# A change to a kernel

A Trainium2 kernel in Tile for eight cores. Each change is traced through the code before it is run; then its result is given, and at the end why.

## The inputs

From the reference program:

~~~python
kernel_name = 'mk_vit_tower_postln_d1_tok_img256_r4_fcc871'
~~~

The reference program's inputs, by name, type and shape, before any split over the cores:

~~~text
x: bfloat16 [8, 64, 128, 64]
L0_tok_W: bfloat16 [64, 1152]
L0_attn_Q: bfloat16 [8, 64, 64]
L0_attn_E: bfloat16 [8, 64, 64]
L0_ffn_Wr: bfloat16 [64, 8]
L0_ffn_br: bfloat16 [8]
L0_ffn_W1: bfloat16 [8, 64, 64]
L0_ffn_b1: bfloat16 [8, 64]
L0_ffn_g1: bfloat16 [8, 64]
L0_ffn_be1: bfloat16 [8, 64]
L0_ffn_m1: bfloat16 [8, 64]
L0_ffn_v1: bfloat16 [8, 64]
L0_ffn_W2: bfloat16 [8, 64, 64]
L0_ffn_b2: bfloat16 [8, 64]
L0_ffn_g2: bfloat16 [8, 64]
L0_ffn_be2: bfloat16 [8, 64]
L0_ffn_m2: bfloat16 [8, 64]
L0_ffn_v2: bfloat16 [8, 64]
L0_ffn_Wo: bfloat16 [8, 64, 64]
L0_ffn_bo: bfloat16 [8, 64]
~~~

## The kernel

This version passes the check below. Lines that stand in the diff are not repeated here, as marked.

~~~python
import ml_dtypes
import numpy as np
from concourse import bass, mybir
BF = mybir.dt.bfloat16
F32 = mybir.dt.float32
AF = mybir.ActivationFunctionType
OP = mybir.AluOpType
AX = mybir.AxisListType
LN_EPS = 1e-5
BN_EPS = 1e-3
def input_shard_spec():
# ... lines 12 to 345 stand in the diff
                OP.mult,
            )
            ev2 = T([128, 8, 256], name=f"ev2_{hf}")
            with tc.collective(replica_groups=G, shared_outs=[ev2[:]], sems=1, stream=f"out{hf}") as cc:
                (recv,) = cc.sems
                cc.remote_dma_broadcast_einops(ev2[:], o[:], remote_sem=recv, repeat="R p f -> S p R f")
                cc.wait_inc(recv, 16, acquire=[ev2[:]])
            for b in range(4):
                eng = nc.sync if b % 2 == 0 else nc.scalar
                eng.dma_start(out=ov[hf, b], in_=ev2[b * 32 : b * 32 + 32, :, :])
~~~

## The check

Each version is built for the chip and then run in the instruction-level simulator with its race detector on. The run must end, and the outputs must be finite and agree with the reference within bounds. A version can fail by a data race, a semaphore race, a deadlock, NaN or inf, wrong values, a read of memory that it has not written, or a refusal by the build. The simulator fills memory that was never written with NaN and refuses most reads of bytes that still belong to an earlier tile. Tile gives a tile its slot at its first write; tiles of one tag take their slots in the order in which the code first writes them, while other ready work may be reordered; a deadlock over slots is found when the kernel is built. The race detector takes semaphore waits and drains, with what follows from them, as order. Queue order serves between TensorE's matmuls and transposes, except in the row-tile case below; on another engine it does not order a compute instruction's write after an earlier compute instruction's read, whatever the distance. It also counts as data races, when nothing orders them, two engines on one PSUM bank and 32-partition quadrant, reads included; two matmuls from different row tiles of one tiling mode into one bank and quadrant; and two Pool instructions in which different Q7 cores both read or both write the same 16 partitions, the cores being counted from each operand's start partition. A wait on an engine's compute instruction covers its earlier compute instructions. Most reads of SBUF or PSUM bytes last written under another tensor's name are refused, padding included.

## Change 1, to the kernel above

~~~diff
--- before.py
+++ after.py
@@ -12,334 +12,413 @@
     return {"x": (None, None, None, ("core_a", "core_b", "hbm"))}
 def _consts():
     eye = np.eye(128)
+    e64 = np.eye(64)
     half = np.arange(128) // 64
     same = (half[:, None] == half[None, :]).astype(np.float64)
-    cen = eye - same / 64
-    ones = same / 64
+    cen64 = e64 - 1.0 / 64
+    f = np.concatenate([np.arange(9), np.arange(1, 8)])
+    p = np.arange(16)
+    ang = 2 * np.pi * f[:, None] * p[None, :] / 16
+    dft = np.where(np.arange(16)[:, None] < 9, np.cos(ang), -np.sin(ang)) / 4
+    d8 = np.zeros((128, 128))
+    for k in range(16):
+        for ob in range(8):
+            for a in range(2):
+                for q in range(8):
+                    d8[k * 8 + ob, ob * 16 + q * 2 + a] = dft[k, a * 8 + q]
+    ii = np.concatenate([e64, e64], axis=0)
+    c1 = np.concatenate([d8, ii, ii, eye], axis=1)
     u = np.arange(128) % 64
     mask = (u[:, None] <= np.arange(64)[None, :]).astype(np.float64)
     em = np.zeros((128, 4, 8))
     for g in range(4):
         em[:64, g, 2 * g] = 1
         em[64:, g, 2 * g + 1] = 1
-    big = np.concatenate([eye, cen, ones, mask, em.reshape(128, 32)], axis=1)
+    c2 = np.concatenate([mask, np.concatenate([cen64, cen64], 0) / 2, same * (np.eye(128) * 0 + 1) / 64, np.concatenate([cen64, cen64], 0), em.reshape(128, 32)], axis=1)
     sel8 = np.zeros((8, 4, 128))
-    sel4 = np.zeros((8, 4, 128))
     for g in range(4):
         sel8[2 * g, g, :64] = 1
         sel8[2 * g + 1, g, 64:] = 1
-        sel4[g, g, :] = 1
-    small = np.concatenate([sel8.reshape(8, 512), sel4.reshape(8, 512), np.full((8, 128), 8.0)], axis=1)
-    f = np.arange(9)[:, None]
-    p = np.arange(16)[None, :]
-    ang = 2 * np.pi * f * p / 16
-    dft = np.concatenate([np.cos(ang), -np.sin(ang)], axis=0) / 4
+    c3 = np.concatenate([sel8.reshape(8, 512), np.full((8, 128), 8.0)], axis=1)
     lt = np.zeros((8, 128, 8))
     for pid in range(8):
         lt[pid, :, :pid] = 1
     b = lambda a: np.ascontiguousarray(a.astype(ml_dtypes.bfloat16))
-    return b(big), b(small), b(dft), np.ascontiguousarray(lt.astype(np.float32))
+    return b(c1), b(c2), b(c3), b(lt)
 def kernel(tc, ins, outs):
     nc = tc.nc
     out = outs[0]
     G = [list(range(8))]
-    big_np, small_np, dft_np, lt_np = _consts()
-    big_d = nc.inline_tensor(big_np, name="c_big")
-    small_d = nc.inline_tensor(small_np, name="c_small")
-    dft_d = nc.inline_tensor(dft_np, name="c_dft")
+    c1_np, c2_np, c3_np, lt_np = _consts()
+    c1_d = nc.inline_tensor(c1_np, name="c_one")
+    c2_d = nc.inline_tensor(c2_np, name="c_two")
+    c3_d = nc.inline_tensor(c3_np, name="c_three")
     lt_d = nc.inline_tensor(lt_np, name="c_lt")
-    pid = nc.sync.partition_id()
-    with tc.sbuf_pool(name="sb", bufs=1) as sb, tc.psum_pool(name="ps", bufs=8) as pp:
+    with (
+        tc.sbuf_pool(name="sb", bufs=1) as sb,
+        tc.psum_pool(name="ps", bufs=8) as pp,
+        tc.manual_schedule(engines={mybir.EngineType.PE}),
+    ):
         cnt = [0]
         def T(shape, dt=BF, name=None):
             return sb.tile(shape, dt, name=name)
         def P(shape=(128, 512), dt=F32):
             cnt[0] += 1
             return pp.tile(list(shape), dt, name=f"ps{cnt[0]}", tag="ps")
-        mm = nc.tensor.matmul
-        w18 = T([18, 64, 2, 64], name="w18")
-        w_in = ins["L0_tok_W"].rearrange("o (k c) -> k o c", k=18)
-        nc.sync.dma_start(out=w18[:, :, 0, :], in_=w_in)
-        nc.scalar.dma_start(out=w18[:, :, 1, :], in_=w_in)
-        dft = T([18, 16], name="dft")
-        nc.scalar.dma_start(out=dft[:], in_=dft_d[:, :])
+        def mm(o, lhsT, rhs, start=True, stop=True, skip=False):
+            return nc.tensor.matmul(o, lhsT=lhsT, rhs=rhs, start=start, stop=stop, skip_group_check=skip)
+        def flat(ap):
+            n = len(ap.shape) - 1
+            names = " ".join("abcdef"[:n])
+            return ap.rearrange(f"p {names} -> p ({names})")
+        v, s, gps = nc.vector, nc.scalar, nc.gpsimd
+        H = [slice(0, 64), slice(64, 128)]
+        w16 = T([128, 8, 2, 64], name="w16")
+        W = ins["L0_tok_W"]
+        for eng, lo, kk, p0 in ((nc.sync, 0, 9, 0), (nc.scalar, 640, 7, 72)):
+            for k in range(0, 1):
+                src = W[:, lo : lo + kk * 64].rearrange("(ob oo) (k c) -> k ob oo c", ob=8, k=kk)
+                dst = w16[p0 : p0 + kk * 8, :, 0, :]
+                eng.dma_start(out=dst.rearrange("(k ob) oo c -> k ob oo c", k=kk), in_=src)
+        c1 = T([128, 384], name="c1")
+        nc.sync.dma_start(out=c1[:], in_=c1_d[:, :])
+        d8, ii, dup, ident = c1[:, 0:128], c1[:, 128:192], c1[:, 128:256], c1[:, 256:384]
         xs = T([128, 4, 136, 8], name="xs")
-        xr = ins["x"].rearrange("(b h) c t v -> (h c) b (t v)", h=2) if False else None
         xin = ins["x"].rearrange("(b h) c t v -> b (h c) (t v)", h=2)
         for b4 in range(4):
-            eng = nc.sync if b4 % 2 == 0 else nc.scalar
-            eng.dma_start(out=xs[:, b4, 0:128, :].rearrange("p t v -> p (t v)"), in_=xin[b4])
-        big = T([128, 480], name="big")
-        nc.sync.dma_start(out=big[:], in_=big_d[:, :])
-        ident, cen, ones = big[:, 0:128], big[:, 128:256], big[:, 256:384]
-        mask = big[:, 384:448]
-        emask = big[:, 448:480].rearrange("p (g e) -> p g e", g=4)
-        lt = T([128, 8], F32, name="lt")
+            eng = nc.scalar if b4 % 2 == 0 else nc.sync
+            eng.dma_start(out=flat(xs[:, b4, 0:128, :]), in_=xin[b4])
+        qd = T([128, 8, 64], name="qd")
+        q_in = ins["L0_attn_Q"].rearrange("h i j -> i h j")
+        nc.sync.dma_start(out=qd[H[0]], in_=q_in)
+        nc.sync.dma_start(out=qd[H[1]], in_=q_in)
+        e_n = T([64, 8, 2, 64], name="e_n")
+        nc.sync.dma_start(out=e_n[:, :, 0, :], in_=ins["L0_attn_E"].rearrange("h i j -> i h j"))
+        c2 = T([128, 352], name="c2")
+        nc.sync.dma_start(out=c2[:], in_=c2_d[:, :])
+        mask, cen_h, ones, cen2 = c2[:, 0:64], c2[:, 64:128], c2[:, 128:256], c2[:, 256:320]
+        emask = c2[:, 320:352].rearrange("p (g e) -> p g e", g=4)
+        lt = T([128, 8], name="lt")
+        pid = nc.sync.partition_id()
         nc.sync.dma_start(out=lt[:], in_=lt_d[bass.ds(pid, 1), :, :].rearrange("o p r -> (o p) r"))
-        qb = T([128, 8, 128], name="qb")
-        e_n = T([64, 8, 2, 64], name="e_n")
-        eb = T([128, 8, 128], name="eb")
+        w1s = T([128, 8, 64], name="w1s")
+        w1_in = ins["L0_ffn_W1"].rearrange("e d h -> d e h")
+        nc.sync.dma_start(out=w1s[H[0]], in_=w1_in)
+        nc.sync.dma_start(out=w1s[H[1]], in_=w1_in)
         w2b = T([128, 4, 128], name="w2b")
-        wb = T([128, 16, 128], name="wb")
-        for t in (wb, qb, eb, w2b):
-            nc.gpsimd.memset(t[:], 0.0)
-        q_in = ins["L0_attn_Q"].rearrange("h i j -> i h j")
-        nc.sync.dma_start(out=qb[0:64, :, 0:64], in_=q_in)
-        nc.scalar.dma_start(out=qb[64:128, :, 64:128], in_=q_in)
-        e_in = ins["L0_attn_E"].rearrange("h i j -> i h j")
-        nc.sync.dma_start(out=e_n[:, :, 0, :], in_=e_in)
-        nc.scalar.dma_start(out=e_n[:, :, 1, :], in_=e_in)
+        w2_in = ins["L0_ffn_W2"].rearrange("(g e) h k -> e h g k", e=2)
+        wo = T([128, 4, 64], name="wo")
         names = ["b1", "g1", "be1", "m1", "v1", "b2", "g2", "be2", "m2", "v2"]
         vec = T([40, 128], name="vec")
         for i, n in enumerate(names):
-            nc.gpsimd.dma_start(out=vec[4 * i : 4 * i + 4, :], in_=ins["L0_ffn_" + n].rearrange("(g e) h -> g (e h)", g=4))
-        w1s = T([128, 8, 64], name="w1s")
-        w1_in = ins["L0_ffn_W1"].rearrange("e d h -> d e h")
-        nc.sync.dma_start(out=w1s[0:64], in_=w1_in)
-        nc.scalar.dma_start(out=w1s[64:128], in_=w1_in)
-        w2_in = ins["L0_ffn_W2"].rearrange("(g e) h k -> e h g k", e=2)
-        nc.sync.dma_start(out=w2b[0:64, :, 0:64], in_=w2_in[0])
-        nc.scalar.dma_start(out=w2b[64:128, :, 64:128], in_=w2_in[1])
-        wo = T([128, 4, 64], name="wo")
-        nc.sync.dma_start(out=wo[:], in_=ins["L0_ffn_Wo"].rearrange("(g e) k d -> (e k) g d", e=2))
+            gps.dma_start(out=vec[4 * i : 4 * i + 4, :], in_=ins["L0_ffn_" + n].rearrange("(g e) h -> g (e h)", g=4))
         wr = T([128, 8], name="wr")
-        nc.gpsimd.dma_start(out=wr[0:64, :], in_=ins["L0_ffn_Wr"][:, :])
-        nc.gpsimd.dma_start(out=wr[64:128, :], in_=ins["L0_ffn_Wr"][:, :])
+        gps.dma_start(out=wr[H[0], :], in_=ins["L0_ffn_Wr"][:, :])
+        gps.dma_start(out=wr[H[1], :], in_=ins["L0_ffn_Wr"][:, :])
         br = T([1, 8], name="br")
-        nc.gpsimd.dma_start(out=br[:], in_=ins["L0_ffn_br"].rearrange("(o e) -> o e", o=1))
+        gps.dma_start(out=br[:], in_=ins["L0_ffn_br"].rearrange("(o e) -> o e", o=1))
         bo = T([8, 64], name="bo")
-        nc.gpsimd.dma_start(out=bo[:], in_=ins["L0_ffn_bo"][:, :])
-        small = T([8, 1152], name="small")
-        nc.gpsimd.dma_start(out=small[:], in_=small_d[:, :])
-        sel8 = small[:, 0:512].rearrange("p (g m) -> p g m", g=4)
-        eights = small[0:1, 1024:1152]
+        gps.dma_start(out=bo[:], in_=ins["L0_ffn_bo"][:, :])
+        c3 = T([8, 640], name="c3")
+        gps.dma_start(out=c3[:], in_=c3_d[:, :])
+        sel8 = c3[:, 0:512].rearrange("p (g m) -> p g m", g=4)
+        eights = c3[0:1, 512:640]
+        s.preload_act_table_set("natural_log_exp_and_others")
+        warm = T([128, 512], name="warm")
+        v.memset(warm[:], 0.0)
         eps_ln = T([128, 1], F32, name="eps_ln")
         eps_bn = T([128, 1], F32, name="eps_bn")
-        nc.vector.memset(eps_ln[:], LN_EPS)
-        nc.vector.memset(eps_bn[:], BN_EPS)
-        stb = T([128, 8, 128], name="stb")
-        gb0 = T([128, 4, 128], name="gb0")
-        nc.vector.memset(stb[:], 0.0)
-        nc.vector.memset(gb0[:], 0.0)
+        v.memset(eps_ln[:], LN_EPS)
+        v.memset(eps_bn[:], BN_EPS)
+        g0b = T([128, 4, 2, 128], name="g0b")
+        v.memset(g0b[:], 0.0)
+        mblk = T([128, 4, 128], name="mblk")
+        v.memset(mblk[:], 0.0)
+        v.memset(w2b[:], 0.0)
+        nc.sync.dma_start(out=w2b[H[0], :, 0:64], in_=w2_in[0])
+        nc.sync.dma_start(out=w2b[H[1], :, 64:128], in_=w2_in[1])
+        nc.sync.dma_start(out=wo[:], in_=ins["L0_ffn_Wo"].rearrange("(g e) k d -> (e k) g d", e=2))
+        wps = P()
+        for i in range(5):
+            mm(wps[:], warm[:, 0:128], warm[:])
+        wt2 = T([128, 16, 8, 8], name="wt2")
+        v.tensor_copy(w16[:, :, 1, :], w16[:, :, 0, :])
         for ib in range(2):
-            wp = P()
-            for o in range(32):
-                src = w18[:, ib * 32 + o].rearrange("k d c -> k (d c)")
-                mm(wp[:, o * 16 : o * 16 + 16], lhsT=src, rhs=dft[:], start=True, stop=True)
-            wv = wp[:].rearrange("c (o p) -> c p o", o=32)
-            nc.vector.tensor_copy(wb[0:64, :, ib * 32 : ib * 32 + 32], wv[0:64])
-            nc.scalar.copy(wb[64:128, :, 64 + ib * 32 : 64 + ib * 32 + 32], wv[64:128])
-        ht = T([128, 4, 128], name="ht")
+            wp = P((128, 4, 128))
+            for o in range(4):
+                mm(wp[:, o, :], flat(w16[:, ib * 4 + o]), d8)
+            dst = wt2[:, :, :, ib * 4 : ib * 4 + 4]
+            src = wp[:].rearrange("c oo (ob qa) -> c qa ob oo", ob=8)
+            if ib == 0:
+                v.tensor_copy(dst, src)
+            else:
+                s.copy(dst, src)
+        for i in range(3):
+            mm(wps[:], warm[:, 0:128], warm[:])
+        zs = T([128, 2, 4, 128], name="zs")
+        sn = T([128, 4, 2, 64], name="sn")
         for b4 in range(4):
-            nc.gpsimd.tensor_copy(xs[:, b4, 128:136, :], xs[:, b4, 127:128, :].to_broadcast([128, 8, 8]))
-            tk = P((128, 128))
-            for p in range(16):
-                rhs = xs[:, b4, p : p + 121 : 8, :]
-                mm(tk[:], lhsT=wb[:, p, :], rhs=rhs, start=p == 0, stop=p == 15)
-            tv = tk[:].rearrange("p (n v) -> p v n", n=16)
-            nc.scalar.copy(ht[:, b4, :].rearrange("p (v n) -> p v n", n=16), tv)
-            ts = tk[:].rearrange("p (n s v) -> p s v n", n=16, s=2)
-            for s in range(2):
-                x = b4 * 2 + s
-                nc.vector.tensor_copy(stb[0:64, x, 0:64].rearrange("p (v n) -> p v n", n=16), ts[0:64, s])
-                nc.vector.tensor_copy(stb[64:128, x, 64:128].rearrange("p (v n) -> p v n", n=16), ts[64:128, s])
-        snb = T([128, 8, 128], name="snb")
-        for i in range(2):
-            sp = P()
-            for k in range(4):
-                mm(sp[:, k * 128 : k * 128 + 128], lhsT=stb[:, i * 4 + k, :], rhs=ident, start=True, stop=True)
-            nc.scalar.copy(snb[:, i * 4 : i * 4 + 4, :].rearrange("p x j -> p (x j)"), sp[:])
+            v.tensor_copy(xs[:, b4, 128:136, :], xs[:, b4, 127:128, :].to_broadcast([128, 8, 8]))
+            zt = [P((128, 17, 8)) for _ in range(2)]
+            for q in range(8):
+                for hf in range(2):
+                    mm(zt[hf][:], wt2[H[hf], 2 * q : 2 * q + 2].rearrange("c a ob oo -> c (a ob oo)"), xs[H[hf], b4, q : q + 129 : 8, :], start=q == 0, stop=q == 7)
+            for hf in range(2):
+                for a in range(2):
+                    dst = zs[H[a], hf, b4, :].rearrange("p (v n) -> p v n", n=16)
+                    src = zt[hf][H[a], a : a + 16, :].rearrange("p n v -> p v n")
+                    (v.tensor_copy if hf == 0 else s.copy)(dst, src)
+            if b4 % 2 == 1:
+                sp = P((128, 2, 2, 64))
+                for bb in range(2):
+                    for hf in range(2):
+                        mm(sp[:, bb, hf, :], zs[:, hf, b4 - 1 + bb, :], ii)
+                (v.tensor_copy if b4 == 1 else s.copy)(flat(sn[:, b4 - 1 : b4 + 1]), flat(sp[:]))
+        st2 = T([128, 2, 512], name="st2")
+        for hf in range(2):
+            dp = P()
+            mm(dp[:], dup, flat(zs[:, hf]))
+            (v.tensor_copy if hf == 0 else s.copy)(st2[:, hf, :], dp[:])
+        gp = P((128, 4, 64))
+        for b4 in range(4):
+            for hf in range(2):
+                mm(gp[H[hf], b4, :], sn[:, b4, hf, :], sn[:, b4, hf, :])
         gc = T([128, 4, 64], name="gc")
-        g0b = T([128, 4, 128], name="g0b")
-        gp0 = P()
-        gp = P()
-        for b4 in range(4):
-            x = 2 * b4
-            mm(gp0[:, b4 * 128 : b4 * 128 + 128], lhsT=snb[:, x, :], rhs=snb[:, x, :], start=True, stop=True)
-        for b4 in range(4):
-            for s in range(2):
-                x = 2 * b4 + s
-                mm(gp[:, b4 * 128 : b4 * 128 + 128], lhsT=snb[:, x, :], rhs=snb[:, x, :], start=b4 == 0 and s == 0, stop=s == 1, skip_group_check=True)
-        gpv = gp[:].rearrange("p (b j) -> p b j", b=4)
-        nc.vector.tensor_copy(gc[0:64], gpv[0:64, :, 0:64])
-        nc.scalar.copy(gc[64:128], gpv[64:128, :, 64:128])
-        nc.vector.tensor_copy(g0b[:].rearrange("p b j -> p (b j)"), gp0[:])
+        v.tensor_copy(flat(gc[:]), flat(gp[:]))
+        v.tensor_copy(e_n[:, :, 1, :], e_n[:, :, 0, :])
+        ep = P()
+        for h in range(8):
+            mm(ep[:, h * 64 : h * 64 + 64], flat(e_n[:, h]), cen2[0:64, :])
+        evv = ep[:].rearrange("p (hp h2 i) -> p h2 hp i", h2=2, hp=4)
+        et = T([128, 2, 4, 64], name="et")
+        s.copy(et[:], evv)
+        epair = T([128, 4, 64], name="epair")
+        for h2 in range(2):
+            gps.tensor_copy(epair[H[h2]], et[H[h2], h2])
+        qtp = P((128, 4, 64))
+        for hp in range(4):
+            mm(qtp[:, hp, :], flat(qd[0:64, 2 * hp : 2 * hp + 2, :]), ident[0:64, 0:64])
+        qt = T([128, 4, 64], name="qt")
+        s.copy(flat(qt[:]), flat(qtp[:]))
+        qs = T([128, 4, 2, 512], name="qs")
+        def queries(hp):
+            for hf in range(2):
+                qp = P()
+                mm(qp[:], flat(qd[H[hf], 2 * hp : 2 * hp + 2, :]), st2[H[hf], hf, :])
+                s.copy(qs[:, hp, hf, :], qp[:])
+        queries(0)
+        queries(1)
+        ysb = T([128, 4, 2, 4, 64], name="ysb")
+        for bp in range(2):
+            yb = [P((128, 2, 4, 64)) for _ in range(2)]
+            for bb in range(2):
+                for hf in range(2):
+                    for h2 in range(2):
+                        mm(yb[hf][H[h2], bb], gc[H[hf], bp * 2 + bb, :], flat(et[H[hf], h2]))
+            for hf in range(2):
+                for bb in range(2):
+                    pass
+                dst = ysb[:, :, hf, bp * 2 : bp * 2 + 2, :].rearrange("p hp b i -> p b hp i")
+                (v.tensor_copy if hf == 0 else s.copy)(dst, yb[hf][:])
+        queries(2)
+        queries(3)
+        mp = P((128, 4, 64))
+        for hp in range(4):
+            for hf in range(2):
+                mm(mp[H[hf]], qt[:, hp, :], flat(ysb[:, hp, hf]), start=hp == 0, stop=hp == 3, skip=True)
+        mc = T([128, 256], name="mc")
+        v.tensor_copy(mc[:], flat(mp[:]))
         every = T([128, 8, 256], name="every")
         with tc.collective(replica_groups=G, shared_outs=[every[:]], sems=1, stream="gram") as cc:
             (recv,) = cc.sems
-            cc.remote_dma_broadcast_einops(every[:], gc[:].rearrange("p b j -> p (b j)"), remote_sem=recv, repeat="R p f -> S p R f")
+            cc.remote_dma_broadcast_einops(every[:], mc[:], remote_sem=recv, repeat="R p f -> S p R f")
             cc.wait_inc(recv, 16, acquire=[every[:]])
-        qs = T([128, 8, 512], name="qs")
-        for h in range(8):
-            qp = P()
-            mm(qp[:], lhsT=qb[:, h, :], rhs=ht[:].rearrange("p b t -> p (b t)"), start=True, stop=True)
-            if h % 2 == 0:
-                nc.scalar.copy(qs[:, h, :], qp[:])
-            else:
-                nc.vector.tensor_copy(qs[:, h, :], qp[:])
-        at = T([128, 8, 512], name="at")
-        for x in range(8):
-            ap_ = P()
-            mm(ap_[:], lhsT=stb[:, x, :], rhs=qs[:, :, x * 64 : x * 64 + 64], start=True, stop=True)
-            nc.vector.tensor_tensor(
-                at[:, x, :].rearrange("p (h t) -> p h t", h=8),
-                ap_[:].rearrange("p (h t) -> p h t", h=8),
-                mask.unsqueeze(1).to_broadcast([128, 8, 64]),
-                OP.mult,
-            )
-        ep = P()
-        for h in range(8):
-            mm(ep[:, h * 64 : h * 64 + 64], lhsT=e_n[:, h].rearrange("i d j -> i (d j)"), rhs=cen[0:64, 0:64], start=True, stop=True)
-        ev = ep[:].rearrange("p (h i) -> p h i", h=8)
-        nc.vector.tensor_copy(eb[0:64, :, 0:64], ev[0:64])
-        nc.scalar.copy(eb[64:128, :, 64:128], ev[64:128])
+        g0p = P((128, 4, 2, 64))
+        for b4 in range(4):
+            for hf in range(2):
+                for h2 in range(2):
+                    mm(g0p[H[h2], b4, hf, :], sn[0:64, b4, hf, :], sn[0:64, b4, hf, :])
+        for h2 in range(2):
+            v.tensor_copy(g0b[H[h2], :, :, h2 * 64 : h2 * 64 + 64], g0p[H[h2]])
+        at = T([128, 2, 2, 2, 512], name="at")
+        for hf in range(2):
+            for bp in range(2):
+                ab = [P((128, 2, 4, 64)) for _ in range(2)]
+                for bb in range(2):
+                    for sub in range(2):
+                        c0 = (bp * 2 + bb) * 128 + sub * 64
+                        for h2 in range(2):
+                            mm(ab[h2][H[sub], bb], st2[H[h2], hf, c0 : c0 + 64], qs[H[h2], :, hf, c0 : c0 + 64])
+                for h2 in range(2):
+                    v.tensor_tensor(
+                        at[:, hf, bp, h2, :].rearrange("p (x t) -> p x t", t=64),
+                        ab[h2][:].rearrange("p b h t -> p (b h) t"),
+                        mask.unsqueeze(1).to_broadcast([128, 8, 64]),
+                        OP.mult,
+                    )
         vt = T([128, 10, 4], F32, name="vt")
         vp = P((128, 40))
-        mm(vp[:], lhsT=vec[:], rhs=ident[0:40, 0:40], start=True, stop=True)
-        nc.vector.tensor_copy(vt[:].rearrange("p a g -> p (a g)"), vp[:])
-        lnv = T([128, 2, 4], F32, name="lnv")
+        mm(vp[:], vec[:], ident[0:40, 0:40])
+        s.copy(flat(vt[:]), vp[:])
         sv = T([128, 2, 4], F32, name="sv")
         tv_ = T([128, 2, 4], F32, name="tv_")
         for l in range(2):
-            B, Gm, Be, M, V = (vt[:, 5 * l + k, :] for k in range(5))
-            nc.scalar.activation(lnv[:, l, :], V, AF.Ln, bias=eps_bn[:])
-            nc.scalar.activation(sv[:, l, :], lnv[:, l, :], AF.Exp, scale=-0.5)
-            nc.gpsimd.tensor_mul(sv[:, l, :], sv[:, l, :], Gm)
-            nc.gpsimd.tensor_sub(tv_[:, l, :], B, M)
-            nc.gpsimd.tensor_mul(tv_[:, l, :], tv_[:, l, :], sv[:, l, :])
-            nc.gpsimd.tensor_add(tv_[:, l, :], tv_[:, l, :], Be)
+            Bb, Gm, Be, M, V = (vt[:, 5 * l + k, :] for k in range(5))
+            s.activation(sv[:, l, :], V, AF.Ln, bias=eps_bn[:])
+            s.activation(sv[:, l, :], sv[:, l, :], AF.Exp, scale=-0.5)
+            gps.tensor_mul(sv[:, l, :], sv[:, l, :], Gm)
+            gps.tensor_sub(tv_[:, l, :], Bb, M)
+            gps.tensor_mul(tv_[:, l, :], tv_[:, l, :], sv[:, l, :])
+            gps.tensor_add(tv_[:, l, :], tv_[:, l, :], Be)
         nt2 = T([128, 4], F32, name="nt2")
-        nc.gpsimd.tensor_scalar_mul(nt2[:], tv_[:, 1, :], -1.0)
-        s2bf = T([128, 4], name="s2bf")
-        nc.vector.tensor_copy(s2bf[:], sv[:, 1, :])
+        gps.tensor_scalar_mul(nt2[:], tv_[:, 1, :], -1.0)
         s2d = T([128, 4, 128], name="s2d")
         for g in range(4):
-            nc.gpsimd.tensor_scalar_mul(s2d[:, g, :], ident, sv[:, 1, g : g + 1])
+            gps.tensor_scalar_mul(s2d[:, g, :], ident, sv[:, 1, g : g + 1])
+        onesf = T([128, 128], name="onesf")
+        gps.memset(onesf[:], 1.0)
+        s2p = P()
+        mm(s2p[:], onesf[:], flat(s2d[:]))
         w2s = T([128, 4, 128], name="w2s")
-        onesf = T([128, 128], name="onesf")
-        nc.gpsimd.memset(onesf[:], 1.0)
-        s2p = P()
-        mm(s2p[:], lhsT=onesf[:], rhs=s2d[:].rearrange("p g k -> p (g k)"), start=True, stop=True)
-        nc.vector.tensor_tensor(w2s[:].rearrange("p g k -> p (g k)"), s2p[:], w2b[:].rearrange("p g k -> p (g k)"), OP.mult)
+        v.tensor_tensor(flat(w2s[:]), s2p[:], flat(w2b[:]), OP.mult)
         wom = T([128, 4], F32, name="wom")
-        nc.vector.tensor_reduce(wom[:], wo[:], AX.X, OP.add)
-        nc.gpsimd.tensor_scalar_mul(wom[:], wom[:], 1.0 / 64)
+        v.tensor_reduce(wom[:], wo[:], AX.X, OP.add)
+        v.tensor_scalar_mul(wom[:], wom[:], 1.0 / 64)
         woc = T([128, 4, 64], name="woc")
-        nc.vector.tensor_tensor(woc[:], wo[:], wom[:].unsqueeze(2).to_broadcast([128, 4, 64]), OP.subtract)
+        gps.tensor_tensor(woc[:], wo[:], wom[:].unsqueeze(2).to_broadcast([128, 4, 64]), OP.subtract)
         t2b = T([128, 4, 8], name="t2b")
-        nc.vector.tensor_tensor(t2b[:], emask, tv_[:, 1, :].unsqueeze(2).to_broadcast([128, 4, 8]), OP.mult)
+        gps.tensor_tensor(t2b[:], emask, tv_[:, 1, :].unsqueeze(2).to_broadcast([128, 4, 8]), OP.mult)
         cv = P((8, 64))
         for g in range(4):
-            mm(cv[:], lhsT=t2b[:, g, :], rhs=woc[:, g, :], start=g == 0, stop=g == 3)
+            mm(cv[:], t2b[:, g, :], woc[:, g, :], start=g == 0, stop=g == 3)
         bom = T([8, 1], F32, name="bom")
-        nc.vector.tensor_reduce(bom[:], bo[:], AX.X, OP.add)
-        nc.gpsimd.tensor_scalar_mul(bom[:], bom[:], -1.0 / 64)
+        v.tensor_reduce(bom[:], bo[:], AX.X, OP.add)
+        v.tensor_scalar_mul(bom[:], bom[:], -1.0 / 64)
         cvec = T([8, 64], name="cvec")
-        nc.vector.scalar_tensor_tensor(cvec[:], bo[:], bom[:], cv[:], OP.add, OP.add)
+        v.scalar_tensor_tensor(cvec[:], bo[:], bom[:], cv[:], OP.add, OP.add)
         mi = T([128, 8, 128], name="mi")
         for r in range(8):
-            nc.gpsimd.tensor_scalar_mul(mi[:, r, :], ident, lt[:, r : r + 1])
-        pf = P((128, 256))
+            gps.tensor_tensor(mi[:, r, :], ident, lt[:, r : r + 1].to_broadcast([128, 128]), OP.mult)
+        bt = T([128, 4, 2, 512], name="bt")
+        h1 = T([128, 512], name="h1")
+        for bp in range(2):
+            bbk = [[P((128, 2, 4, 64)) for _ in range(2)] for _ in range(2)]
+            for hf in range(2):
+                for bb in range(2):
+                    for sub in range(2):
+                        for h2 in range(2):
+                            mm(bbk[hf][sub][H[h2], bb], sn[H[sub], bp * 2 + bb, hf, :], at[H[sub], hf, bp, h2, bb * 256 : bb * 256 + 256], start=bb == 0, stop=sub == 0, skip=True)
+            for hf in range(2):
+                for bb in range(2):
+                    c0 = (bp * 2 + bb) * 128 + 64
+                    mm(bbk[hf][1][:, bb], g0b[:, bp * 2 + bb, hf, :], qs[:, :, hf, c0 : c0 + 64], start=False, stop=True, skip=True)
+            for hf in range(2):
+                for sub in range(2):
+                    dst = bt[:, :, hf, :].rearrange("p hp (b sb t) -> p sb b hp t", sb=2, b=4)[:, sub, bp * 2 : bp * 2 + 2]
+                    (v.tensor_copy if hf == 0 else s.copy)(dst, bbk[hf][sub][:])
+        pf = P((128, 4, 64))
         for r in range(8):
-            mm(pf[:], lhsT=mi[:, r, :], rhs=every[:, r, :], start=r == 0, stop=r == 7)
-        pv = pf[:].rearrange("p (b j) -> p b j", b=4)
-        nc.vector.tensor_copy(gb0[0:64, :, 0:64], pv[0:64])
-        nc.scalar.copy(gb0[64:128, :, 64:128], pv[64:128])
-        gb1 = T([128, 4, 128], name="gb1")
-        nc.vector.tensor_tensor(gb1[:], gb0[:], g0b[:], OP.add)
-        bt = T([128, 8, 512], name="bt")
-        h1 = T([128, 512], name="h1")
-        for hb in range(2):
-            for x in range(hb * 4, hb * 4 + 4):
-                b4, s = divmod(x, 2)
-                bp = P()
-                mm(bp[:], lhsT=snb[:, x, :], rhs=at[:, x, :], start=True, stop=False)
-                mm(bp[:], lhsT=(gb1 if s else gb0)[:, b4, :], rhs=qs[:, :, x * 64 : x * 64 + 64], start=False, stop=True)
-                dst = bt[:, :, x * 64 : x * 64 + 64]
-                src = bp[:].rearrange("p (h t) -> p h t", h=8)
-                if x % 2 == 0:
-                    nc.scalar.copy(dst, src)
-                else:
-                    nc.vector.tensor_copy(dst, src)
-            c0 = hb * 256
+            mm(flat(pf[:]), mi[:, r, :], every[:, r, :], start=r == 0, stop=r == 7)
+        v.tensor_copy(mblk[H[0], :, 0:64], pf[H[0]])
+        v.tensor_copy(mblk[H[1], :, 64:128], pf[H[1]])
+        yps = []
+        for bp in range(2):
+            c0 = bp * 256
             yp = P((128, 256))
-            mm(yp[:], lhsT=cen, rhs=ht[:].rearrange("p b t -> p (b t)")[:, c0 : c0 + 256], start=True, stop=False)
-            for h in range(8):
-                mm(yp[:], lhsT=eb[:, h, :], rhs=bt[:, h, c0 : c0 + 256], start=False, stop=h == 7)
-            sq = T([128, 256], name=f"sq{hb}")
-            nc.scalar.activation(sq[:], yp[:], AF.Square)
+            yps.append(yp)
+            for hf in range(2):
+                mm(yp[H[hf], :], cen_h, st2[:, hf, c0 : c0 + 256], start=True, stop=False, skip=True)
+            for hp in range(4):
+                for hf in range(2):
+                    mm(yp[H[hf], :], epair[:, hp, :], bt[:, hp, hf, c0 : c0 + 256], start=False, stop=False, skip=True)
+            for bb in range(2):
+                for hf in range(2):
+                    b4 = bp * 2 + bb
+                    mm(yp[H[hf], bb * 128 : bb * 128 + 128], mblk[:, b4, hf * 64 : hf * 64 + 64], st2[:, hf, b4 * 128 : b4 * 128 + 128], start=False, stop=bb == 1, skip=True)
+        for bp in range(2):
+            yp = yps[bp]
+            c0 = bp * 256
+            sq = T([128, 256], name=f"sq{bp}")
+            s.activation(sq[:], yp[:], AF.Square)
             vp1 = P((128, 256))
-            mm(vp1[:], lhsT=ones, rhs=sq[:], start=True, stop=True)
-            lv = T([128, 256], F32, name=f"lv{hb}")
-            nc.scalar.activation(lv[:], vp1[:], AF.Ln, bias=eps_ln[:])
-            rs = T([128, 256], F32, name=f"rs{hb}")
-            nc.scalar.activation(rs[:], lv[:], AF.Exp, scale=-0.5)
-            nc.vector.tensor_tensor(h1[:, c0 : c0 + 256], yp[:], rs[:], OP.mult)
+            mm(vp1[:], ones, sq[:])
+            lv = T([128, 256], F32, name=f"lv{bp}")
+            s.activation(lv[:], vp1[:], AF.Ln, bias=eps_ln[:])
+            rs = T([128, 256], F32, name=f"rs{bp}")
+            s.activation(rs[:], lv[:], AF.Exp, scale=-0.5)
+            v.tensor_tensor(h1[:, c0 : c0 + 256], yp[:], rs[:], OP.mult)
+        a1 = T([128, 2, 4, 512], name="a1")
+        h2t = T([128, 2, 4, 512], name="h2t")
+        def layer1(g):
+            zp = [P() for _ in range(2)]
+            for hf in range(2):
+                mm(zp[hf][:], flat(w1s[H[hf], 2 * g : 2 * g + 2, :]), h1[H[hf], :])
+            for hf in range(2):
+                s.activation(a1[:, hf, g, :], zp[hf][:], AF.Relu, bias=tv_[:, 0, g : g + 1], scale=sv[:, 0, g : g + 1])
+        def layer2(hf, g):
+            zp = P()
+            mm(zp[:], w2s[:, g, :], a1[:, hf, g, :])
+            v.scalar_tensor_tensor(
+                h2t[:, hf, g, :].rearrange("p (b t) -> p b t", b=4),
+                zp[:].rearrange("p (b t) -> p b t", b=4),
+                nt2[:, g : g + 1],
+                wbc[:, g, :].unsqueeze(1).to_broadcast([128, 4, 128]),
+                OP.max,
+                OP.mult,
+            )
         lg = P((128, 8))
-        mm(lg[:], lhsT=eights, rhs=br[:], start=True, stop=False)
+        mm(lg[:], eights, br[:], start=True, stop=False)
         for b4 in range(4):
-            mm(lg[:], lhsT=h1[:, b4 * 128 : b4 * 128 + 128], rhs=wr[:], start=False, stop=b4 == 3)
+            mm(lg[:], h1[:, b4 * 128 : b4 * 128 + 128], wr[:], start=False, stop=b4 == 3)
+        layer1(0)
         mx = T([128, 1], F32, name="mx")
-        nc.vector.tensor_reduce(mx[:], lg[:], AX.X, OP.max)
+        v.tensor_reduce(mx[:], lg[:], AX.X, OP.max)
         nmx = T([128, 1], F32, name="nmx")
-        nc.vector.tensor_scalar_mul(nmx[:], mx[:], -0.125)
+        v.tensor_scalar_mul(nmx[:], mx[:], -0.125)
         ex = T([128, 8], F32, name="ex")
         es = T([128, 1], F32, name="es")
-        nc.scalar.activation(ex[:], lg[:], AF.Exp, bias=nmx[:], scale=0.125, accum_out=es[:])
+        s.activation(ex[:], lg[:], AF.Exp, bias=nmx[:], scale=0.125, accum_out=es[:])
         ri = T([128, 1], F32, name="ri")
-        nc.vector.reciprocal(ri[:], es[:])
+        v.reciprocal(ri[:], es[:])
         w = T([128, 8], name="w")
-        nc.vector.tensor_scalar_mul(w[:], ex[:], ri[:])
+        v.tensor_scalar_mul(w[:], ex[:], ri[:])
         wtp = P((8, 128))
-        mm(wtp[:], lhsT=w[:], rhs=ident, start=True, stop=True)
+        mm(wtp[:], w[:], ident)
         wt = T([8, 128], name="wt")
-        nc.vector.tensor_copy(wt[:], wtp[:])
+        v.tensor_copy(wt[:], wtp[:])
+        layer1(1)
+        wbp = P((128, 4, 128))
+        for g in range(4):
+            mm(wbp[:, g, :], sel8[:, g, :], wt[:])
+        wbc = T([128, 4, 128], name="wbc")
+        v.tensor_copy(flat(wbc[:]), flat(wbp[:]))
         wtl = T([8, 4, 4, 32], name="wtl")
-        nc.vector.tensor_copy(wtl[:], wt[:].rearrange("e (t l) -> e l t", l=4).unsqueeze(2).to_broadcast([8, 4, 4, 32]))
-        wbp = P()
-        for g in range(4):
-            mm(wbp[:, g * 128 : g * 128 + 128], lhsT=sel8[:, g, :], rhs=wt[:], start=True, stop=True)
-        wbc = T([128, 4, 128], name="wbc")
-        nc.scalar.copy(wbc[:].rearrange("p g t -> p (g t)"), wbp[:])
-        a1 = T([128, 2, 4, 512], name="a1")
-        h2 = T([128, 2, 4, 512], name="h2")
+        gps.tensor_copy(wtl[:], wt[:].rearrange("e (t l) -> e l t", l=4).unsqueeze(2).to_broadcast([8, 4, 4, 32]))
+        for hf in range(2):
+            for g in range(4):
+                layer2(hf, g)
+                if hf == 0 and g < 2:
+                    layer1(g + 2)
         ov = out.rearrange("(b f) (r th l) d -> f b th r (l d)", f=2, r=8, l=4)
         for hf in range(2):
-            ph = slice(64 * hf, 64 * hf + 64)
-            for g in range(4):
-                zp = P()
-                mm(zp[:], lhsT=w1s[ph, 2 * g : 2 * g + 2, :].rearrange("p e h -> p (e h)"), rhs=h1[ph, :], start=True, stop=True)
-                nc.scalar.activation(a1[:, hf, g, :], zp[:], AF.Relu, bias=tv_[:, 0, g : g + 1], scale=sv[:, 0, g : g + 1])
-            for g in range(4):
-                zp = P()
-                mm(zp[:], lhsT=w2s[:, g, :], rhs=a1[:, hf, g, :], start=True, stop=True)
-                nc.vector.scalar_tensor_tensor(
-                    h2[:, hf, g, :].rearrange("p (b t) -> p b t", b=4),
-                    zp[:].rearrange("p (b t) -> p b t", b=4),
-                    nt2[:, g : g + 1],
-                    wbc[:, g, :].unsqueeze(1).to_broadcast([128, 4, 128]),
-                    OP.max,
-                    OP.mult,
-                )
+            ph = H[hf]
             yp = P((128, 256))
             for l in range(4):
-                yo = yp[:, l * 64 : l * 64 + 64]
-                wl = wtl[:, l].rearrange("e b t -> e (b t)")
-                mm(yo, lhsT=wl, rhs=cvec[:], start=l == 0, stop=False, skip_group_check=True)
+                mm(yp[:, l * 64 : l * 64 + 64], flat(wtl[:, l]), cvec[:], start=l == 0, stop=False, skip=True)
             for l in range(4):
-                yo = yp[:, l * 64 : l * 64 + 64]
-                mm(yo, lhsT=h1[ph, :].rearrange("p (m l) -> p l m", l=4)[:, l, :], rhs=cen[ph, 64 * hf : 64 * hf + 64], start=False, stop=False, skip_group_check=True)
+                mm(yp[:, l * 64 : l * 64 + 64], h1[ph, :].rearrange("p (m l) -> p l m", l=4)[:, l, :], cen2[ph, :], start=False, stop=False, skip=True)
+            for l in range(4):
                 for g in range(4):
-                    mm(yo, lhsT=h2[:, hf, g, :].rearrange("p (m l) -> p l m", l=4)[:, l, :], rhs=woc[:, g, :], start=False, stop=g == 3, skip_group_check=True)
+                    mm(yp[:, l * 64 : l * 64 + 64], h2t[:, hf, g, :].rearrange("p (m l) -> p l m", l=4)[:, l, :], woc[:, g, :], start=False, stop=g == 3, skip=True)
             sq = T([128, 256], F32, name=f"sq2_{hf}")
-            nc.scalar.activation(sq[:], yp[:], AF.Square)
+            s.activation(sq[:], yp[:], AF.Square)
             vs = T([128, 4], F32, name=f"vs{hf}")
-            nc.vector.tensor_reduce(vs[:], sq[:].rearrange("p (l d) -> p l d", l=4), AX.X, OP.add)
-            nc.scalar.activation(vs[:], vs[:], AF.Ln, bias=eps_ln[:], scale=1.0 / 64)
+            v.tensor_reduce(vs[:], sq[:].rearrange("p (l d) -> p l d", l=4), AX.X, OP.add)
+            s.activation(vs[:], vs[:], AF.Ln, bias=eps_ln[:], scale=1.0 / 64)
             rs = T([128, 4], F32, name=f"rs2_{hf}")
-            nc.scalar.activation(rs[:], vs[:], AF.Exp, scale=-0.5)
+            s.activation(rs[:], vs[:], AF.Exp, scale=-0.5)
             o = T([128, 256], name=f"o{hf}")
-            nc.vector.tensor_tensor(
+            v.tensor_tensor(
                 o[:].rearrange("p (l d) -> p l d", l=4),
                 yp[:].rearrange("p (l d) -> p l d", l=4),
                 rs[:].unsqueeze(2).to_broadcast([128, 4, 64]),
~~~

### Trace

1. Hunks in order.
 - `_consts`: new arrays c1 [128,384], c2 [128,352], c3 [8,640], lt now bf16.
 - Pools: `manual_schedule` on PE; PSUM tag `ps` keeps 8 slots of one bank.
 - Loads: `w16` by two 4-dim DMAs, `qd`, `e_n`, `w1s`, `w2b`, fewer queues.
 - Warm-up matmuls into `wps`; token weights through `d8` into `wt2`.
 - Tokens in `zt[hf]`, `zs`, `sn`, `st2`; Gram in `gp`.
 - `et`, `epair` (Pool copies), `qt`, `qs`, `ysb`, `mp`; the collective now sends `mc`.
 - `g0b`, `at`, the BN preparation (more of it on Pool), `bt` through `bbk`, `mblk`, `yps`.
 - FFN split into `layer1`/`layer2`; the output matmuls reordered.

2. Constants. c1 is 128+64+64+128 = 384: `ii` = 128:192, `dup` = 128:256, `ident` = 256:384. c2 is 64+64+128+64+32 = 352. c3 is 512+128 = 640. All slices agree.

3. Token weights. `f` holds 0..8 and 1..7, 16 rows. Dropping the sines of f=0 and f=8 is exact, since sin(0) and sin(pi p) vanish. The second load starts at column 640 = 10*64, the sine row of f=1. Partitions 72 + 56 = 128, so `w16` is fully written before `v.tensor_copy(w16[:, :, 1, :], ...)`.

4. Does the DMA destination `"(k ob) oo c -> k ob oo c"` mis-address? Its second dim steps one partition. The Trainium skill's DMA page warns that the DGE takes partitions from dim 0 only. Here k (step 8 rows) and ob (step 1 row) merge into one partition dim of 72, and on the source ob and oo merge, so each side can be carried with one partition dim and three dims in all. Whether the builder merges them is not shown. A residual risk, not a finding.

5. Tokens. `wt2[H[hf], 2q:2q+2]` gives 128 columns (a, ob, oo). `xs[..., q : q+129 : 8, :]` takes 17 rows; for q=7 the last is 135, inside 136 and written by the pad copy. `zs[H[a]]` takes rows a..a+15. `ii` and `dup` then add both halves, which gives the 16 taps. The sum matches the old one.

6. Row tiles. Could two K=64 matmuls at rows 0 and 64 share a bank and quadrant?
 - `zt[hf]`, `yb[hf]`, `ab[h2]`, `bbk[hf][sub]`, `qp` and `zp[hf]` each take one row half per tile, so one per bank.
 - `gp`, `mp` and the LN `yp` contract over 128 rows and split only by column half. `g0p` uses `sn[0:64]` for every matmul.
 - `bbk[hf][1]` mixes row half 64 with the full-array `g0b` matmul, which is another tiling mode. Closed.

7. Accumulation. In `bbk`, `start=bb == 0` clears each column half's quadrants once per bank; bb=1 with start False finds clear bits and overwrites. The `g0b` matmul then adds. `mp` and `yp` interleave hf in disjoint quadrants. The Trainium skill's PSUM page makes the zero region bank times written quadrants, so neither half clears the other.

8. Algebra of `mc`. `yb` is G times centred E per head, at partitions H[h2]; `qt[:, hp, :]` contracts (h2, j'), leaving [i, (b c)] summed over heads. `mblk[:, b4, hf*64:...]` is non-zero only in rows H[hf], and `st2` holds the token in both halves, so one copy counts. `cen_h` carries 1/2 because both halves contribute. This equals the old prefix term carried through Q and E.

9. Slots. PE keeps code order. The two `bbk` sets take 4 + 4 = 8 tiles, each evacuated by DVE or ACT with no later PE result needed. `yps` holds two, then `vp1` two, `lg`, `layer1(0)` two and `wtp`: eight at most. `wps` has no reader and ends after its eighth matmul. No cycle appears.

10. Unwritten bytes. `g0b`, `mblk` and `w2b` are memset before their blocks are filled. `wbc` is assigned before the first `layer2` call. `epair` is written in both halves. Closed.

11. Pool instructions. The new lines are
 `for h2 in range(2): gps.tensor_copy(epair[H[h2]], et[H[h2], h2])`.
 For h2=1 both operands start at partition 64, so counting from the start, core 0 takes 64-79 and core 3 takes 112-127. Every other Pool compute operation here starts at partition 0: `gps.memset(onesf[:], 1.0)` writes 64-79 with core 4, and `gps.tensor_mul(sv[:, l, :], sv[:, l, :], Gm)` reads and writes 64-79 with core 4. Different cores therefore read and write the same 16-partition groups, which the check counts as a race unless ordered. The old code's Pool operations all started at 0, so this pairing is new.

12. Does anything order them? The GPSIMD page of the Trainium skill says consecutive Pool instructions are no barrier between cores and asks for a wait on the producer's completion semaphore.
 - `epair` is read only by the PE matmuls into `yp`, which come after `bt` and `pf`. A wait there on Pool comes later than the `sv`, `tv_`, `s2d`, `woc`, `t2b` and `mi` work.
 - The first `sv` multiplication waits on ACT's `Exp`. That follows ACT's `et` copy and PE's `vp`, neither of which waits for the `epair` copy to finish.
 - `onesf` has no input, so it may run before or after the copy. Its only reader is `s2p`, which does not stand before the `epair` copy.
 - The operands share no bytes, so a data dependency from Tile's tracking gives no edge.
 On the printed lines the pair stays unordered. Whether Tile adds a wait for this core hazard by itself is not shown.

13. Is the pair far apart in time? `vp` follows `at` on PE, so the h2=1 copy has probably ended by then. Distance is no order for the detector, which takes waits and drains.

14. Remaining places. `gps.tensor_tensor(mi...)`, `woc`, `t2b` and `wtl` read SBUF only. DVE reads of PSUM have one PSUM input each. The reordered output matmuls keep one `start` at l=0 per bank. The activation set named has exp and ln, and relu is filler in every set.

15. Weighing. The arithmetic, PSUM flags, row tiles and slots close. Two places stay open: the split partition dim of the `w16` load, a build or addressing risk, and the Pool copy at partition 64, which by the stated rule conflicts with the partition-0 Pool work and has no chain ordering it. The second is the stronger. The forecast is a data race between Pool instructions on partitions 64 to 127, with a pass possible if Tile itself puts a wait there.

Verdict before the run: it fails with a data race (chance of passing: 45 in 100).

### Result

The version read memory that it had not written, or went out of bounds.

~~~text
concourse.bass_interp.WorkerFailure: Worker process crashed during simulation: 1 (exit code 1), 2 (exit code 1), 3 (exit code 1), 4 (exit code 1), 5 (exit code 1), 6 (exit code 1), 8 (exit code 1)
Worker 1 raised ValueError: w16_102: access pattern [[8192, 7], [128, 64], [1, 64]] at element offset 73728, with 2-byte elements, spans bytes [0, 16256) of each partition, counted from the tensor's first byte there, but the tensor's bytes there are [0, 2048). On trn2 a run past the end does not wrap into the next partition: it lands on whatever is allocated after the tensor in the same one. Keep the access inside the tensor, or allocate one tensor that covers the whole range
(The other workers' errors are in this exception's `raised`, and on stderr.)
~~~

## Trying a fix

Step 4 of the trace left this place open as a risk. Offset 73728 is 72 * 1024, the seven-k load of `w16`. Its step 8192 covers eight rows, and `[128, 64]` is ob merged with oo, so ob walks along one partition: (63 * 128 + 64) * 2 = 16256 bytes against 2048.

~~~diff
--- before.py
+++ after.py
@@ -77,8 +77,8 @@
         W = ins["L0_tok_W"]
         for eng, lo, kk, p0 in ((nc.sync, 0, 9, 0), (nc.scalar, 640, 7, 72)):
-            for k in range(0, 1):
-                src = W[:, lo : lo + kk * 64].rearrange("(ob oo) (k c) -> k ob oo c", ob=8, k=kk)
-                dst = w16[p0 : p0 + kk * 8, :, 0, :]
-                eng.dma_start(out=dst.rearrange("(k ob) oo c -> k ob oo c", k=kk), in_=src)
+            for k in range(kk):
+                src = W[:, lo + k * 64 : lo + k * 64 + 64].rearrange("(ob oo) c -> ob oo c", ob=8)
+                dst = w16[p0 + k * 8 : p0 + k * 8 + 8, :, 0, :]
+                eng.dma_start(out=dst, in_=src)
         c1 = T([128, 384], name="c1")
         nc.sync.dma_start(out=c1[:], in_=c1_d[:, :])
~~~

Each k gets its own DMA whose leading dim is eight partitions, followed by oo and c inside the 2048-byte row. The nine and seven loads still write all 128 partitions in the order that `d8` expects. Source ob and oo could merge, but `c1` loads show a mergeable leading partition dim being kept. The first fault hid the Pool pair of steps 11 and 12: the `epair` copy at partition 64 may still race with Pool work at partition 0. That keeps the odds near even. Chance of passing: 50 in 100.

The patched version passed the check.

The run confirms that the sixteen per-k loads stay inside `w16` and give right values; the patched version was not run on a chip. The try's "`c1` loads show a mergeable leading partition dim being kept" had no run behind it, since change 1 stopped at a `w16` load; it is this pass that bears out that the eight partitions stay in dim 0. The patch cures the fault. It gives up the two-load form: nine DMAs on `nc.sync` and seven on `nc.scalar` stand in for two. The forecast's "The first fault hid the Pool pair" is not borne out: the `epair` copy is untouched, and no race was reported.

## Why change 1 failed

The deciding rule is on the DMA page that step 4 cites: the SBUF side takes its partitions from dim 0 alone, and later steps stay inside that partition's row. The fault is real on trn2 too: the page records that such a DMA builds, runs and puts data in unrelated SBUF bytes.

Before the change, `w_in` was rearranged to `k o c` on the DRAM side, and `w18[:, :, 0, :]` went in unsplit, with its 18 partitions in dim 0.

The trace in hindsight. Step 4 went wrong. It found the right place, then assumed that "k (step 8 rows) and ob (step 1 row) merge into one partition dim of 72". The view puts k alone in dim 0. On the source k steps 64 and ob 8*1152 = 9216, and ob and oo merge on both sides. Applying the cited warning to the written dims gives the failure, so "A residual risk, not a finding" was unearned.

Step 3's "`w16` is fully written" is false for the same reason: it counted 72 + 56 partitions without checking the access pattern.

Steps 11 to 13 and 15 ranked the `epair` Pool copy first. The first run stopped at the `w16` load and did not test that. The patched version keeps the copy and passed, so the forecast race was not reported. Step 15's "has no chain ordering it" is therefore not borne out, though the pass does not show what ordered the pair. Step 12 had left open whether Tile adds a wait, so step 15 could say only that no order was found in the printed lines.

To carry over. When a DMA's SBUF side is rearranged so that a partition split such as `(k ob)` leaves ob in a later dim, write out every step in elements and compare the span of the later dims with one row of the tile.
